# A change to a kernel

A Trainium2 kernel in raw Bass. Each change is traced through the code before it is run; then its result is given, and at the end why.

## The inputs

The reference program's inputs, by name, type and shape:

~~~text
x: float32 [2, 512, 128]
ctx_1024: float32 [2, 154, 128]
mask_BxS2_bk0: bool [2, 154]
mask_BxS_ik0: int32 [2, 512]
L0_xattn_Wq: float32 [32, 128]
L0_xattn_bq: float32 [32]
L0_xattn_Wk: float32 [32, 128]
L0_xattn_bk: float32 [32]
L0_xattn_Wo: float32 [128, 1024]
L0_xattn_bo: float32 [128]
L0_ffn_ln1_w: float32 [128]
L0_ffn_ln1_b: float32 [128]
L0_ffn_ln2_w: float32 [128]
L0_ffn_ln2_b: float32 [128]
L0_ffn_conv_w: float32 [128, 1, 3]
L0_ffn_attn_w: float32 [128, 384]
L0_ffn_proj_w: float32 [128, 128]
L0_ffn_router_w: float32 [128, 4]
L0_ffn_expert_wv: float32 [4, 128, 1024]
L0_ffn_expert_proj: float32 [4, 512, 128]
L1_xattn_Wq: float32 [128, 1024]
L1_xattn_Wkv: float32 [128, 2048]
L1_xattn_Wout: float32 [1024, 128]
L1_xattn_bout: float32 [128]
L1_ffn_Win: float32 [128, 64]
L1_ffn_bin_: float32 [64]
L1_ffn_W1: float32 [64, 16]
L1_ffn_b1: float32 [64, 16]
L1_ffn_W2: float32 [64, 16]
L1_ffn_b2: float32 [64]
L1_ffn_Wout: float32 [64, 128]
L1_ffn_bout: float32 [128]
~~~

## The kernel

This version passes the check below. Parts that the changes do not touch are left out, as marked.

~~~python
from contextlib import ExitStack
import numpy as np
import concourse.bass as bass
from concourse import mybir
F32 = mybir.dt.float32
BF16 = mybir.dt.bfloat16
I32 = mybir.dt.int32
U8 = mybir.dt.uint8
ALU = mybir.AluOpType
ACT = mybir.ActivationFunctionType
AX = mybir.AxisListType
P = 128
B, T, D = 2, 512, 128
QT = T // P
NT = B * QT
KEYS = 154
KM, KR = 128, 26
KPAD = 160
HA, HDA = 8, 4
HB, HDB = 16, 8
# ... lines 21 to 32 stand in the diff
SPLIT = 9 * HDB
SHIFT = SPLIT + 3
HG = 4
(V_LN1W, V_LN1B, V_LN2W, V_LN2B, V_CONV, V_W1, V_B1, V_W2, V_BIN, V_B2, V_BQ, V_BK, V_HM) = (
    0, 1, 2, 3, 4, 7, 15, 23, 31, 32, 33, 34, 35)
V_N = 43
R_BO, R_BOUT1, R_BOUT2, R_RANK, R_N = 0, 1, 2, 3, 4
class Own:
    def __init__(self, eng, sem):
        self.eng, self.sem, self.n = eng, sem, 0
# ... lines 43 to 45 left out
    def wait(self):
        self.eng.wait_ge(self.sem, self.n)
class Carve:
    def __init__(self, tensor):
        self.t, self.at = tensor, 0
    def f32(self, cols, rows=P):
        a = self.t[0:rows, self.at:self.at + cols]
        self.at += cols
        return a
    def bf16(self, cols, rows=P):
        return self.f32(cols // 2, rows).bitcast(BF16)
def program(nc, t_in, out):
    ctx = ExitStack()
    with ctx:
        def sb(name, shape, dt=F32):
            return ctx.enter_context(nc.sbuf_tensor(name, shape, dt))
        def sem(name):
            return ctx.enter_context(nc.semaphore(name))
        X = sb("X", [P, NT, D])
        U = sb("U", [P, NT, D])
        XN = sb("XN", [P, NT, D])
        XT = sb("XT", [P, B, T])
        HT = sb("HT", [P, B, T + 2])
        HC2 = sb("HC2", [P, B, T])
        vec = sb("vec", [P, V_N])
        rowv = sb("rowv", [P, R_N, D])
        cst = sb("cst", [P, 3, P])
        cstb = sb("cstb", [P, 3, P], BF16)
        cossin = sb("cossin", [P, 2, T])
        ctxT = sb("ctxT", [P, B, KPAD])
        ones = sb("ones", [P, P])
        onesb = sb("onesb", [P, P], BF16)
# ... lines 78 to 84 left out
        mraw = sb("mraw", [P, 2, GH])
        umax = sb("umax", [P, 2, GH])
        usum = sb("usum", [P, 3, GH])
        urec = sb("urec", [P, 3, GH])
# ... lines 89 to 114 left out
        assert c.at <= 7632
# ... lines 116 to 118 left out
        yn = c.f32(QT * D).rearrange("p (t d) -> p t d", t=QT)
        yT = c.f32(T).rearrange("p (t q) -> p t q", t=QT)
        BIGW = 22000
        big = sb("big", [P, BIGW])
        c = Carve(big)
# ... lines 124 to 145 stand in the diff
        for b in range(B):
            ks.append(c.bf16(HB * T, SHIFT).rearrange("p (h t) -> p h t", h=HB))
            qs.append(c.bf16(HB * T, SHIFT).rearrange("p (h t) -> p h t", h=HB))
        at = c.at
# ... lines 150 to 152 left out
        assert c.at <= BIGW, c.at
        c.at = at
# ... lines 155 to 158 left out
        c.at = HB * T - E * FC * D
        pj = c.f32(E * FC * D).rearrange("p (e f d) -> p e f d", e=E, f=FC)
        c.at = HB * T
# ... lines 162 to 164 left out
        c.at = 3 * UW + 4 * BLK * P
# ... lines 166 to 169 left out
        PS = ctx.enter_context(nc.psum_tensor("PS", [P, 8, 512], F32))
        scr_qk = nc.dram_tensor("scr_qk", (B, 2, SPLIT, HB, T), BF16, kind="Internal").ap()
        scr_m = nc.dram_tensor("scr_m", (B, 3, HB * QT * P), BF16, kind="Internal").ap()
        F_UNIT = (3, 6, 9)
# ... lines 174 to 188 left out
        PREC = list(prec_jobs())
# ... lines 190 to 195 left out
        ld_a, ld_wq, ld_wo, ld_mask, ld_vec, ld_cst, ld_rows, ld_c, ld_b, ld_moe, ld_d = (sem(n) for n in (
            "ld_a", "ld_wq", "ld_wo", "ld_mask", "ld_vec", "ld_cst", "ld_rows", "ld_c", "ld_b", "ld_moe", "ld_d"))
        zeroed = sem("zeroed")
        zeroedB = sem("zeroedB")
        zeroedC = sem("zeroedC")
        LNS = ("a", "u", "b", "m", "c", "d")
        ln_var = {n: sem(f"ln_var_{n}") for n in LNS}
        ln_rstd = {n: sem(f"ln_rstd_{n}") for n in LNS}
# ... lines 204 to 212 stand in the diff
        unit_exp = {s: sem(f"unit_exp_{s}") for s in "AC"}
        unit_rec = {s: sem(f"unit_rec_{s}") for s in "AC"}
        unit_norm = {s: sem(f"unit_norm_{s}") for s in "AC"}
        unit_turned = {s: sem(f"unit_turned_{s}") for s in "AC"}
        unit_PT = {s: sem(f"unit_PT_{s}") for s in "AC"}
        tile_mm = {s: sem(f"tile_mm_{s}") for s in "AC"}
        tile_added = {s: sem(f"tile_added_{s}") for s in "AC"}
# ... lines 220 to 240 left out
            "s_in_mm", "s_in_ready", "relu_ready", "ffn_mm", "ffn_added"))
        stored = sem("stored")
        own_dve = sem("own_dve")
# ... lines 244 to 250 stand in the diff
        PART_PIECES = ((0, 1), (3, 4), (2,))
        LAST = 2
        J_JOIN = GH - 2
# ... lines 254 to 260 left out
        S_MAX = (64 - M_MERGE) // 2
        S_TAIL = 17
        S_LN = 21
# ... lines 264 to 271 stand in the diff
            k = 2 * (m - M_MERGE)
            return [((j,), 5 + (k + j) % 3, s1_mm, s1_max, k + j + 1) for j in range(2)]
        def av_bank(b, g):
            return 4 + g % 2 if b else 4
        ident = cst[:, 0, :]
        identb, mask_qk, mask_kq = cstb[:, 0, :], cstb[:, 1, :], cstb[:, 2, :]
        block = ctx.enter_context(nc.Block())
        @block.sync
# ... lines 280 to 298 stand in the diff
            sp.wait_ge(zeroed, Z_WOUT)
            for j in range(2):
                sp.dma_start(woutZ[64 * j:64 * j + 64, :, j, :],
# ... lines 302 to 309 left out
            sp.wait_ge(tile_mm["A"], NT)
            for b in range(B):
                sp.dma_start(ks[b][SPLIT:SHIFT].rearrange("r h t -> r (h t)").rearrange("r (n p) -> r n p", p=P),
                             onesb[0:3].unsqueeze(1).to_broadcast([3, HB * T // P, P])).then_inc(ones_ready, 16)
            for b in range(B):
                for a in range(3):
                    sp.wait_ge(part_ready[b], a + 1)
                    sp.dma_start(scr_qk[b, 1].rearrange("(x y d) h t -> y (d h) x t", x=3, y=3)[a],
                                 P3[:, 1, a, :].unsqueeze(1).to_broadcast([P, 3, T])).then_inc(scr_written[b], 16)
                    sp.dma_start(scr_qk[b, 0].rearrange("(x y d) h t -> x (d h) y t", x=3, y=3)[a],
                                 P3[:, 0, a, :].unsqueeze(1).to_broadcast([P, 3, T])).then_inc(scr_written[b], 16)
# ... lines 321 to 335 left out
            for k, ((lo, hi), _) in enumerate(PIECES):
                sp.wait_ge(ffn_added, k + 1)
                sp.dma_start(out.rearrange("b (t p) d -> p (b t) d", p=P)[:, lo:hi, :], X[:, lo:hi, :]).then_inc(stored, 16)
# ... lines 339 to 350 stand in the diff
            def ln_rsqrt(name, seqs=range(B), tiles=None):
                for b in seqs:
                    pool.wait_ge(ln_var[name], b + 1)
                    s = slice(*(tiles or (b * QT, b * QT + QT)))
                    pool.tensor_tensor(rstd[:, s], ve[:, s], minus_half[:, s], ALU.pow).then_inc(ln_rstd[name], 1)
            def unit_norms(st, between={}):
                for u in range(UNITS[st]):
                    if u in between:
                        between[u]()
                    pool.wait_ge(unit_rec[st], u + 1)
# ... lines 361 to 364 left out
                    pool.tensor_tensor(pn[:, 0:GH * P].rearrange("p (h k) -> p h k", h=GH),
                                       Pt[u % 3][:, :, 0:KM], r.to_broadcast([P, GH, KM]), ALU.mult).then_inc(unit_norm[st], 1)
                    pool.tensor_tensor(pn[:, GH * P:BLK * P].rearrange("p (h k) -> p h k", h=GH)[:, :, 0:KR],
                                       Pt[u % 3][:, :, KM:KEYS], r.to_broadcast([P, GH, KR]), ALU.mult).then_inc(unit_norm[st], 1)
            ln_rsqrt("a")
            pool.memset(woutZ, 0.0).then_inc(zeroed, 1)
            pool.memset(ones[:], 1.0).then_inc(zeroed, 1)
            pool.memset(HT[:, :, 0:2], 0.0).then_inc(zeroed, 1)
            pool.memset(kz, 0.0).then_inc(zeroed, 1)
# ... lines 374 to 376 left out
            pool.wait_ge(tile_mm["A"], NT)
# ... lines 378 to 382 left out
            pool.tensor_tensor(qk, qk, P3[:, :, 0, :], ALU.subtract).then_inc(part_step, 1)
# ... lines 384 to 386 left out
            pool.tensor_tensor(P3[:, :, 2, :], qk, P3[:, :, 1, :], ALU.subtract).then_inc(part_ready[1], 1)
# ... lines 388 to 400 left out
            pool.memset(PN[0][:, GH * P:BLK * P], 0.0).then_inc(zeroedC, 1)
            def second_blocks():
                pool.wait_ge(unit_norm["C"], 2)
                pool.wait_ge(moe_mm, E * B)
                pool.memset(PN[1][:, GH * P:BLK * P], 0.0).then_inc(zeroedC, 1)
# ... lines 406 to 411 left out
        def _(dve):
            own = Own(dve, own_dve)
            tile = lambda n: slice(n, n + 1)
            def ln_stats(name, src, b, ready, tiles=None):
                ready()
                lo, hi = tiles or (b * QT, b * QT + QT)
                for n in range(lo, hi):
                    own(dve.bn_stats(stats[:, n, :], src[:, n, :]))
                own.wait()
                for n in range(lo, hi):
                    own(dve.bn_aggr(mv[:, n, :], stats[:, n, :]))
                own.wait()
                s = slice(lo, hi)
                dve.tensor_scalar(ve[:, s], mv[:, s, 1], EPS, None, ALU.add).then_inc(ln_var[name], 1)
            def ln_apply(name, src, dst, b, tiles=None):
                dve.wait_ge(ln_rstd[name], b + 1)
# ... lines 428 to 435 stand in the diff
                        add_tile(st, (u - 4) // PER[st])
                    if u < n_u:
                        for k, (h0, h1) in enumerate(BANK_HEADS):
                            dve.wait_ge(scores_mm[st], 3 * u + k + 1)
                            s = PS[:, k, 0:(h1 - h0) * KEYS].rearrange("p (h k) -> p h k", h=h1 - h0)
                            own(dve.tensor_reduce(mraw[:, u % 2, h0:h1], s, AX.X, ALU.max))
                        own.wait()
                        sc = bias(u)
                        own(dve.tensor_scalar(umax[:, u % 2, :], mraw[:, u % 2, :], sc, None, op0))
                    if u >= 1:
                        v = u - 1
                        dve.wait_ge(unit_exp[st], v + 1)
                        dve.reciprocal(urec[:, v % 3, :], usum[:, v % 3, :]).then_inc(unit_rec[st], 1)
                    if u < n_u:
                        own.wait()
                        if u >= 3:
                            dve.wait_ge(unit_norm[st], 2 * (u - 2))
                        for k, (h0, h1) in enumerate(BANK_HEADS):
                            s = PS[:, k, 0:(h1 - h0) * KEYS].rearrange("p (h k) -> p h k", h=h1 - h0)
                            dve.scalar_tensor_tensor(
                                Pt[u % 3][:, h0:h1, :], s, sc,
                                umax[:, u % 2, h0:h1].unsqueeze(2).to_broadcast([P, h1 - h0, KEYS]),
                                op0, ALU.subtract).then_inc(unit_shift[st], 1)
                    if u in between:
# ... lines 460 to 494 stand in the diff
                own.wait()
            def constants():
# ... lines 497 to 499 left out
                dve.tensor_copy(cstb[:], cst[:]).then_inc(consts_ready, 1)
                own(dve.tensor_copy(rowbias[:], maskx[:]))
                own.wait()
                own(dve.tensor_scalar(rowbias[:], rowbias[:], -1.0, 1.0, ALU.mult, ALU.add))
# ... lines 504 to 510 stand in the diff
                ln_stats("u", X, b, lambda: dve.wait_ge(tile_added["A"], QT * b + QT))
            def ln_b_stats(b):
                ln_apply("u", X, U, b)
                ln_stats("b", U, b, lambda: dve.wait_ge(ln_norm["u"], QT * b + QT))
            def convolve(b):
                dve.wait_ge(ln_T["b"], b + 1)
                dve.wait_ge(zeroed, Z_ALL)
                h = HT[:, b, :]
                o = HC2[:, b, :]
                own(dve.tensor_scalar(o, h[:, 0:T], vec[:, V_CONV:V_CONV + 1], None, ALU.mult))
                own.wait()
                own(dve.scalar_tensor_tensor(o, h[:, 1:T + 1], vec[:, V_CONV + 1:V_CONV + 2], o, ALU.mult, ALU.add))
                own.wait()
                dve.scalar_tensor_tensor(o, h[:, 2:T + 2], vec[:, V_CONV + 2:V_CONV + 3], o,
                                         ALU.mult, ALU.add).then_inc(conv_ready, 1)
            def rotate(b):
                dve.wait_ge(ld_b, 64)
                for s in range(2):
                    dve.wait_ge(qkv_mm, 4 * b + 2 * s + 2)
                    own(dve.tensor_tensor(qk[:, s], PS[:, 3 + 2 * s, :], cossin[:, 0], ALU.mult))
                    own(dve.tensor_tensor(tsin[:, s], PS[:, 4 + 2 * s, :], cossin[:, 1], ALU.mult))
                own.wait()
                dve.tensor_tensor(qk, qk, tsin, ALU.add).then_inc(qk_ready, 1)
            def split_first():
# ... lines 535 to 537 left out
                own(dve.tensor_tensor(qk, qk, P3[:, :, 0, :], ALU.subtract))
                own.wait()
# ... lines 540 to 546 stand in the diff
            convolve(0)
            add_tile("A", NT - 1)
            ln_u_stats(1)
            rotate(0)
            split_first()
            ln_b_stats(1)
# ... lines 553 to 555 left out
            def split_maxima(b):
# ... lines 557 to 559 left out
                own.wait()
                own(dve.tensor_copy(nm3[:, b, 0], nmf[:, 0]))
                own.wait()
                own(dve.tensor_tensor(nmf[:, 1], nmf[:, 0], nm3[:, b, 0], ALU.subtract))
                own.wait()
                own(dve.tensor_copy(nm3[:, b, 1], nmf[:, 1]))
                own.wait()
                dve.tensor_tensor(nm3[:, b, 2], nmf[:, 1], nm3[:, b, 1], ALU.subtract).then_inc(m_split, 1)
            def maximum(m):
                b, n = divmod(m, 32)
                hp, qt = divmod(n, QT)
                for heads, bank, mm_done, max_done, count in max_parts(m):
# ... lines 572 to 574 left out
                    dve.tensor_reduce(mB[:, b, h:h + k, qt], PS[:, bank:bank + k, 0:(qt + 1) * P],
                                      AX.X, ALU.max).then_inc(max_done, 1)
# ... lines 577 to 582 left out
            def normalise_outputs(b):
                for qt in range(QT):
# ... lines 585 to 588 left out
                    own.wait()
                    if b:
                        dve.wait_ge(yT_mm, b)
                    dve.tensor_tensor(yn[:, qt].rearrange("p (h d) -> p h d", h=HB), yv[:, :, 0:HDB],
                                      rB[:, n % 2, :].unsqueeze(2).to_broadcast([P, HB, HDB]), ALU.mult).then_inc(y_norm, 1)
            def add_attention(b):
                dve.wait_ge(proj_mm, b + 1)
                s = slice(QT * b, QT * b + QT)
                dve.tensor_tensor(U[:, s, :], PS[:, 5, :].rearrange("p (t d) -> p t d", t=QT), U[:, s, :],
                                  ALU.add).then_inc(attn_added, 1)
            def x_plus_u(b):
                s = slice(QT * b, QT * b + QT)
                own(dve.tensor_tensor(X[:, s, :], X[:, s, :], U[:, s, :], ALU.add))
                own.wait()
            def route(b):
# ... lines 604 to 609 left out
                own.wait()
                own(dve.tensor_tensor(lg[:, 1, s], lg[:, 0, s], mx[:, 0, s].unsqueeze(2).to_broadcast([P, QT, E]), ALU.is_equal))
                own.wait()
                own(dve.tensor_tensor(lg[:, 2, s], lg[:, 1, s],
                                      rowv[:, R_RANK, 0:QT * E].rearrange("p (n e) -> p n e", e=E), ALU.mult))
                own.wait()
# ... lines 616 to 670 left out
            for k in range(2, E * B * FC):
# ... lines 672 to 682 left out
                elif k == 5 * FC:
                    ln_stats("c", X, 0, lambda: dve.wait_ge(moe_added, QT * E))
# ... lines 685 to 688 left out
            def ln_c_stats():
                ln_stats("c", X, 1, lambda: dve.wait_ge(moe_added, QT * E * B))
# ... lines 691 to 699 left out
            units("C", lambda u: rowbias[:, tile(u // 2)], {
# ... lines 701 to 704 left out
                2 * QT + 3: lambda: ln_stats("d", X, 0, lambda: dve.wait_ge(tile_added["C"], QT)),
# ... lines 706 to 723 left out
            def add_last(b):
                for k in PART_PIECES[b]:
                    (lo, hi), bank = PIECES[k]
                    dve.wait_ge(ffn_mm, k + 1)
                    dve.tensor_tensor(X[:, lo:hi, :], PS[:, bank, 0:(hi - lo) * D].rearrange("p (t d) -> p t d", d=D),
                                      X[:, lo:hi, :], ALU.add).then_inc(ffn_added, 1)
            add_tile("C", NT - 2)
            ln_stats("d", X, 1, lambda: dve.wait_ge(tile_added["C"], NT - 1), PARTS[1])
# ... lines 732 to 734 left out
            add_tile("C", NT - 1)
            ln_stats("d", X, 2, lambda: dve.wait_ge(tile_added["C"], NT), PARTS[2])
# ... lines 737 to 746 left out
        def _(act):
            def copy(dst, src, scale=1.0):
                return act.activation(dst, src, ACT.Copy, scale=scale)
# ... lines 750 to 759 stand in the diff
                    if u >= 2:
# ... lines 761 to 769 stand in the diff
                            i = act.activation(Pt[u % 3][:, h, :], Pt[u % 3][:, h, :], ACT.Exp,
                                               accum_out=usum[:, u % 3, h:h + 1])
                        i.then_inc(unit_exp[st], 1)
                    if u in between:
                        between[u]()
# ... lines 775 to 789 stand in the diff
                    act.wait_ge(preC_mm, n + 1)
                    bank = fold_bank(n)
                    if kind == "k":
                        if n == 0:
                            act.wait_ge(zeroed, Z_ALL)
                        for j in range(2):
                            r = slice(64 * j, 64 * j + 64)
                            copy(kz[r, i % 2, j, :], PS[r, bank, 0:B * KEYS], float(HDC) ** -0.5).then_inc(preC_act, 1)
                    elif kind == "v":
                        copy(vT[:, i % 4, :], PS[:, bank, 0:B * KPAD]).then_inc(preC_act, 1)
                    elif kind == "kk":
                        copy(kkC[:, :, i * KEYS:(i + 1) * KEYS],
                             PS[:, bank, 0:B * KEYS].rearrange("p (b k) -> p b k", b=B)).then_inc(preC_act, 1)
                    elif kind == "vw":
                        g, b = i
                        copy(vwCm[:, b, 512 * g:512 * g + 512], PS[:, bank, :]).then_inc(preC_act, 1)
                    elif kind == "vr":
                        g, b = i
                        copy(vwCr[:, b, g, :], PS[:, bank, 0:D]).then_inc(preC_act, 1)
                    else:
                        copy(XN[:, QT * i:QT * i + QT, :].rearrange("p t d -> p (t d)"), PS[:, bank, :]).then_inc(preC_act, 1)
# ... lines 811 to 822 stand in the diff
            copy_C(F_UNIT[1], F_LN)
            ln_out("b", HT[:, :, 2:T + 2], *ln1, seqs=(1,))
            copy_C(F_LN, len(PREC))
            act.wait_ge(scr_written[B - 1], 16 * 6)
            def turn_outputs(b):
                act.wait_ge(yT_mm, b + 1)
                copy(yT[:].rearrange("p t q -> p (t q)"), PS[:, LN_BANK, :]).then_inc(yT_ready, 1)
            ln2 = (vec[:, V_LN2W:V_LN2W + 1], vec[:, V_LN2B:V_LN2B + 1])
            for n in range(B * 4 * QT * 2):
# ... lines 832 to 837 left out
                act.activation(PTb[:, slot:slot + 2, 0:w], PS[:, 2 * pair:2 * pair + 2, 0:w], ACT.Exp,
                               scale=float(HDB) ** -0.5).then_inc(st_exp, 1)
# ... lines 840 to 852 left out
            def ln_d_out(b):
                lo, hi = PARTS[b]
                act.wait_ge(ln_turned["d"], b + 1)
                copy(XT[:].rearrange("p b t -> p (b t)")[:, lo * P:hi * P], PS[:, LN_BANK, 0:(hi - lo) * P]).then_inc(ln_T["d"], 1)
            def inner_input(b):
                lo, hi = PARTS[b]
                act.wait_ge(s_in_mm, b + 1)
                act.activation(sT[:, lo * P:hi * P], PS[:, S_BANK[b], 0:(hi - lo) * P], ACT.Identity,
                               bias=vec[:, V_BIN:V_BIN + 1]).then_inc(s_in_ready, 1)
                act.wait_ge(s_in_ready, b + 1)
            def inner_units(b, js):
                c = slice(PARTS[b][0] * P, PARTS[b][1] * P)
                for j in js:
                    act.activation(RJ[:, j, c], sT[:, c], ACT.Relu, scale=vec[:, V_W1 + j:V_W1 + j + 1],
                                   bias=vec[:, V_B1 + j:V_B1 + j + 1]).then_inc(relu_ready, 1)
# ... lines 868 to 881 left out
        def _(pe):
            def mm(o, lhsT, rhs, start=True, stop=True):
# ... lines 884 to 894 stand in the diff
                for u in range(n_u + 3):
# ... lines 896 to 913 stand in the diff
                        b = n // QT
# ... lines 915 to 927 stand in the diff
                    if 2 <= u <= n_u + 1:
                        v = u - 2
                        pe.wait_ge(unit_norm[st], 2 * v + 2)
                        if v >= 1:
                            pe.wait_ge(unit_PT[st], v)
                        elif st == "A":
                            pe.wait_ge(preA_act, len(PREA))
# ... lines 935 to 941 stand in the diff
                        between[u]()
# ... lines 943 to 958 stand in the diff
                            g, j = divmod(h, 4)
# ... lines 960 to 965 stand in the diff
                    done.append(done[-1] + k)
                for n in range(n0, n1):
                    kind, i, _ = PREC[n]
# ... lines 969 to 975 stand in the diff
                    elif 3 <= n < F_LATE:
                        pe.wait_ge(preC_act, done[n - 2])
                    elif n >= F_LATE + 2:
                        pe.wait_ge(preC_act, done[n - 1])
                    if kind == "kk":
                        pe.wait_ge(preC_act, done[1 + PREC.index(("k", i // 2, 2))])
                    elif kind in ("vw", "vr"):
                        pe.wait_ge(preC_act, done[1 + PREC.index(("v", 2 * i[0] + 1, 1))])
                    if kind == "k":
                        q = mm(PS[:, bank, 0:B * KEYS], wkC[:, i * P:i * P + P], ctxT[:, :, 0:KEYS])
                    elif kind == "v":
                        q = mm(PS[:, bank, 0:B * KPAD], wvC[:, i * P:i * P + P], ctxT[:])
                    elif kind == "kk":
                        q = mm(PS[:, bank, 0:B * KEYS], wqT[:, i // 2, :], kz[:, (i // 2) % 2, i % 2, :])
                    elif kind == "vw":
                        g, b = i
                        for c in range(2):
                            q = mm(PS[:, bank, 256 * c:256 * c + 256], vT[:, (2 * g + c) % 4, b * KPAD:b * KPAD + KM],
                                   woutZ[:, 2 * g + c])
                    elif kind == "vr":
                        g, b = i
                        for j in range(4):
                            c = 2 * g + j // 2
                            q = mm(PS[32 * j:32 * j + 32, bank, 0:D], vT[:, c % 4, b * KPAD + KM:b * KPAD + KPAD],
                                   woutZ[:, c, j % 2, :])
                    else:
                        pe.wait_ge(conv_ready, i + 1)
# ... lines 1003 to 1026 stand in the diff
                pe.wait_ge(conv_ready, b + 1)
                if b:
                    pe.wait_ge(qk_ready, b)
                else:
                    pe.wait_ge(tile_added["A"], NT)
                for s in range(4):
                    mm(PS[:, 3 + s, :], aqkv[:, s, :], HC2[:, b, :]).then_inc(qkv_mm, 1)
# ... lines 1034 to 1042 left out
            pe.wait_ge(consts_ready, 1)
            def turn_maxima(b):
# ... lines 1045 to 1047 left out
                pe.transpose(PS[0:HB * QT, 6, 0:P], mB[:, b].rearrange("p h t -> p (h t)"), ident).then_inc(m_turned, 1)
# ... lines 1049 to 1258 left out
def _layout(a):
    f32 = np.float32
    vec = np.zeros((P, V_N), f32)
# ... lines 1262 to 1269 left out
        vec[r, V_BIN] = a["L1_ffn_bin_"]
        vec[r, V_B2] = a["L1_ffn_b2"]
# ... lines 1272 to 1292 left out
def kernel(**inputs):
# ... lines 1294 to 1297 left out
    t_in = {k[3:]: nc.dram_tensor(k, a.shape, mybir.dt.from_np(a.dtype), kind="ExternalInput").ap()
# ... lines 1299 to 1303 left out
~~~

## The check

Each version is built for the chip and then run in the instruction-level simulator with its race detector on. The run must end, and the outputs must be finite and agree with the reference within bounds. A version can fail by a data race, a semaphore race, a deadlock, NaN or inf, wrong values, a read of memory that it has not written, or a refusal by the build. The simulator fills memory that was never written with NaN and refuses most reads of bytes that still belong to an earlier tile.

## Change 1, to the kernel above

~~~diff
--- before.py
+++ after.py
@@ -21,12 +21,15 @@
 HC, HDC = 16, 64
 GH = 8
 BANK_HEADS = ((0, 3), (3, 6), (6, 8))
+ROW0 = 4
+TURNED = 4 * 8 - ROW0
 UW = GH * KEYS
 BLK = GH + GH // 4
 E, FF = 4, 512
 FC = FF // P
 NEG = -1.0e30
 EPS = 1.0e-5
+LEAST = -3.0e38
 MASK_NEG = 1.0e6
 M1 = 64
 ROWS = 96
@@ -124,22 +127,18 @@
         Pt = [c.f32(UW).rearrange("p (h k) -> p h k", h=GH) for _ in range(3)]
         PN = [c.f32(BLK * P) for _ in range(2)]
         PT = [c.f32(BLK * P).rearrange("p (n q) -> p n q", n=BLK) for _ in range(2)]
-        kkA = c.f32(B * UW).rearrange("p (b n) -> p b n", b=B)
+        K4 = c.f32(B * 2 * KEYS).rearrange("p (b j k) -> p b j k", b=B, j=2)
+        Q4 = c.f32(B * T).rearrange("p (b t) -> p b t", b=B)
         vwAm = c.f32(B * HA * D).rearrange("p (b n) -> p b n", b=B)
         vwAr = c.f32(B * 2 * D).rearrange("p (b g o) -> p b g o", b=B, g=2)
         woT = c.f32(HA * D)
-        KzA = c.f32(B * UW, ROWS).rearrange("p (b h k) -> p b h k", b=B, h=HA)
-        KTA = c.f32(B * KEYS, HA * HDA).rearrange("p (b k) -> p b k", b=B)
-        wqA = c.f32(D, ROWS)
-        wkTA = c.f32(HA * HDA)
-        bqA = c.f32(HA, HA * HDA)
-        browb = c.bf16(B * UW).rearrange("p (h b k) -> p h b k", h=HA, b=B)
-        bias8 = c.f32(B * KEYS, HA)
-        rest8 = c.f32(B * KEYS, HA)
-        part8 = c.bf16(3 * B * KEYS, HA).rearrange("p (a b k) -> p a b k", a=3, b=B)
-        mrow = c.f32(B * KEYS, HA)
-        mask_words = c.f32(B * KEYS // 4, HA).bitcast(I32)
-        masku = mask_words.bitcast(U8)
+        wk3 = c.f32(3 * HA * HDA)
+        wq3 = c.f32(3 * HA * HDA)
+        wqA = c.f32(D, HA * HDA)
+        own4 = c.f32(4)
+        e4, s4, b4, r4 = c.f32(1), c.f32(1), c.f32(1), c.f32(1)
+        mask_words = c.f32(B * KEYS // 4).bitcast(I32)
+        masku = mask_words.bitcast(U8).rearrange("p (b k) -> p b k", b=B)
         assert c.at <= BIGW, c.at
         c = Carve(big)
         ks, qs = [], []
@@ -204,9 +203,9 @@
         ln_norm = {n: sem(f"ln_norm_{n}") for n in LNS}
         ln_turned = {n: sem(f"ln_turned_{n}") for n in LNS if n != "u"}
         ln_T = {n: sem(f"ln_T_{n}") for n in LNS if n != "u"}
-        preA_mm, preA_act, ktA_ready = sem("preA_mm"), sem("preA_act"), sem("ktA_ready")
-        bqA_ready, bias8_mm = sem("bqA_ready"), sem("bias8_mm")
-        kzA_ready, part8_ready, brow_ready, consts_ready = sem("kzA_ready"), sem("part8_ready"), sem("brow_ready"), sem("consts_ready")
+        preA_mm, preA_act = sem("preA_mm"), sem("preA_act")
+        ld_own, k4_mm, k4_ready, wq_mm, wq_ready = sem("ld_own"), sem("k4_mm"), sem("k4_ready"), sem("wq_mm"), sem("wq_ready")
+        s4_ready, q4_mm, q4_ready, consts_ready = sem("s4_ready"), sem("q4_mm"), sem("q4_ready"), sem("consts_ready")
         preC_mm, preC_act = sem("preC_mm"), sem("preC_act")
         scores_mm = {s: sem(f"scores_mm_{s}") for s in "AC"}
         unit_shift = {s: sem(f"unit_shift_{s}") for s in "AC"}
@@ -244,7 +243,12 @@
         UNITS = {"A": NT, "C": 2 * NT}
         PER = {"A": 1, "C": 2}
         LN_BANK = 7
-        Z_EARLY, Z_WOUT, Z_ALL = 8, 9, 12
+        Q4_BANK = (2, 7)
+        LN_B_BANK = (3, LN_BANK)
+        T_BANK = {"A": 4, "C": 3}
+        OUT_BANK = {"A": 7, "C": 6}
+        SHIFTS = {"A": 2, "C": 3}
+        Z_OWN, Z_CTX, Z_E, Z_EARLY, Z_WOUT, Z_ALL = 1, 2, 7, 11, 12, 15
         PARTS = ((0, QT), (QT, NT - 1), (NT - 1, NT))
         S_BANK = (7, 1, 0)
         PIECES = (((0, 2), 2), ((2, 4), 3), ((7, 8), 6), ((4, 6), 4), ((6, 7), 5))
@@ -264,8 +268,7 @@
         K_LNM = 5
         K_LNC = 5 * FC + 6
         U_LNC, U_LND = 5, 2 * QT + 6
-        PREA = ([("kk", 0, k) for k in range(3)] + [("vw", 0, k) for k in range(2)] + [("kk", 1, k) for k in range(3)]
-                + [("vr", 0, 0)] + [("vw", 1, k) for k in range(2)] + [("vr", 1, 0)])
+        PREA = [(kind, b, k) for b in range(B) for kind, k in (("vw", 0), ("vw", 1), ("vr", 0))]
         def max_parts(m):
             if m < M_MERGE:
                 return [((0, 1), 2 * (m % 3), s_mm, s_max, m + 1)]
@@ -280,19 +283,14 @@
         def _(sp):
             i = t_in
             sp.dma_start(ctxT[:, :, 0:KEYS], i["ctxT"]).then_inc(ld_a, 16)
-            sp.dma_start(wkTA, i["A_WkT"]).then_inc(ld_a, 16)
+            sp.dma_start(wk3.rearrange("p (r n) -> p r n", r=3),
+                         i["A_WkT"].unsqueeze(1).to_broadcast([P, 3, HA * HDA])).then_inc(ld_a, 16)
+            sp.dma_start(wqA, i["A_Wq"]).then_inc(ld_wq, 16)
+            sp.dma_start(cst[:], i["consts"]).then_inc(ld_cst, 16)
+            sp.dma_start(mask_words, i["mask_keys"].to_broadcast([P, B * KEYS // 4])).then_inc(ld_mask, 16)
             sp.dma_start(vec[:], i["vec"]).then_inc(ld_vec, 16)
-            sp.wait_ge(zeroed, 1)
-            sp.dma_start(wqA[0:HA * HDA], i["A_Wq"]).then_inc(ld_wq, 16)
-            sp.dma_start(cst[:], i["consts"]).then_inc(ld_cst, 16)
-            sp.dma_start(mask_words, i["mask_keys"].to_broadcast([HA, B * KEYS // 4])).then_inc(ld_mask, 16)
             sp.dma_start(rowv[:], i["rows"].unsqueeze(0).to_broadcast([P, R_N, D])).then_inc(ld_rows, 16)
             sp.dma_start(maskx[:], i["mask_x"]).then_inc(ld_rows, 16)
-            sp.wait_ge(zeroed, Z_EARLY)
-            sp.wait_ge(part8_ready, 1)
-            for a in range(3):
-                sp.dma_start(browb[32 * a:32 * a + 1].rearrange("p h b k -> p h (b k)"),
-                             part8[:, a].rearrange("p b k -> p (b k)")).then_inc(brow_ready, 16)
             sp.dma_start(wkC, i["C_Wk"]).then_inc(ld_c, 16)
             sp.dma_start(wvC, i["C_Wv"]).then_inc(ld_c, 16)
             sp.dma_start(wqT, i["C_WqT"].rearrange("(c p) d -> p c d", p=P)).then_inc(ld_c, 16)
@@ -339,12 +337,14 @@
             sp.wait_ge(stored, 16 * len(PIECES))
         @block.gpsimd
         def _(pool):
-            pool.memset(wqA, 0.0).then_inc(zeroed, 1)
+            pool.memset(own4, 0.0).then_inc(zeroed, 1)
             pool.memset(ctxT[:, :, KEYS:KPAD], 0.0).then_inc(zeroed, 1)
-            pool.memset(KzA, 0.0).then_inc(zeroed, 1)
+            pool.memset(e4, 0.0).then_inc(zeroed, 1)
+            pool.wait_ge(zeroed, 3)
+            for g in range(4):
+                pool.memset(e4[32 * g:32 * g + 1], 1.0).then_inc(zeroed, 1)
             pool.memset(minus_half[:], -0.5).then_inc(zeroed, 1)
             pool.memset(onesb[:], 1.0).then_inc(zeroed, 1)
-            pool.memset(browb, 0.0).then_inc(zeroed, 1)
             for r in range(2):
                 pool.memset(PN[r][:, GH * P:BLK * P], 0.0).then_inc(zeroed, 1)
             pool.wait_ge(zeroed, Z_EARLY)
@@ -428,8 +428,32 @@
                 for n in range(*(tiles or (b * QT, b * QT + QT))):
                     dve.tensor_scalar(dst[:, n, :], src[:, n, :], mv[:, n, 0:1], rstd[:, tile(n)],
                                       ALU.subtract, ALU.mult).then_inc(ln_norm[name], 1)
+            def units_A(between={}):
+                for u in range(NT + 1):
+                    if u < NT:
+                        s = PS[:, 0:4, 0:2 * KEYS].rearrange("p g (j k) -> p g j k", j=2)
+                        dve.wait_ge(scores_mm["A"], 4 * (u + 1))
+                        own(dve.tensor_reduce(mraw[:, u % 2, :].rearrange("p (g j) -> p g j", j=2), s, AX.X, ALU.max))
+                        own.wait()
+                        own(dve.tensor_scalar(umax[:, u % 2, :], mraw[:, u % 2, :], LEAST, None, ALU.max))
+                        own.wait()
+                        if u >= 3:
+                            dve.wait_ge(unit_norm["A"], 2 * (u - 2))
+                        for k in range(2):
+                            m = umax[:, u % 2, 4 * k:4 * k + 4].rearrange("p (g j) -> p g j", j=2)
+                            dve.scalar_tensor_tensor(
+                                Pt[u % 3][:, 4 * k:4 * k + 4, :].rearrange("p (g j) k -> p g j k", j=2), s[:, 2 * k:2 * k + 2], LEAST,
+                                m.unsqueeze(3).to_broadcast([P, 2, 2, KEYS]), ALU.max, ALU.subtract).then_inc(unit_shift["A"], 1)
+                    if u >= 1:
+                        v = u - 1
+                        dve.wait_ge(unit_exp["A"], v + 1)
+                        dve.reciprocal(urec[:, v % 3, :], usum[:, v % 3, :]).then_inc(unit_rec["A"], 1)
+                    if u >= 4:
+                        add_tile("A", u - 4)
+                    if u in between:
+                        between[u]()
             def units(st, bias, between={}):
-                op0 = ALU.max if st == "A" else ALU.add
+                op0 = ALU.add
                 n_u = UNITS[st]
                 for u in range(n_u + 1):
                     if u >= 4 and (u - 4) % PER[st] == PER[st] - 1:
@@ -460,35 +484,26 @@
                         between[u]()
             def add_tile(st, n):
                 dve.wait_ge(tile_mm[st], n + 1)
-                dve.tensor_tensor(X[:, n, :], PS[:, 6, 0:D], X[:, n, :], ALU.add).then_inc(tile_added[st], 1)
+                dve.tensor_tensor(X[:, n, :], PS[:, OUT_BANK[st], 0:D], X[:, n, :], ALU.add).then_inc(tile_added[st], 1)
             for b in range(B):
                 ln_stats("a", X, b, lambda: dve.wait_ge(ld_x[b], 16))
-            dve.wait_ge(ld_vec, 16)
-            dve.tensor_scalar(bqA, vec[0:32, V_HM:V_HM + HA], vec[0:32, V_BQ:V_BQ + 1], None, ALU.mult).then_inc(bqA_ready, 1)
-            dve.wait_ge(preA_mm, 1)
-            dve.tensor_scalar(KTA, PS[0:32, 0, 0:B * KEYS].rearrange("p (b k) -> p b k", b=B),
-                              vec[0:32, V_BK:V_BK + 1], None, ALU.add).then_inc(ktA_ready, 1)
-            dve.wait_ge(ktA_ready, 1)
-            dve.wait_ge(zeroed, 3)
-            def keys_by_head(b):
-                dve.tensor_tensor(KzA[0:HA * HDA, b], KTA[:, b:b + 1, :].to_broadcast([32, HA, KEYS]),
-                                  vec[0:32, V_HM:V_HM + HA].unsqueeze(2).to_broadcast([32, HA, KEYS]),
-                                  ALU.mult).then_inc(kzA_ready, 1)
-            keys_by_head(0)
-            dve.wait_ge(ld_mask, 16)
-            own(dve.tensor_scalar(mrow, masku, NEG, None, ALU.mult))
-            own.wait()
-            dve.wait_ge(bias8_mm, 1)
-            own(dve.scalar_tensor_tensor(bias8, PS[0:HA, 1, 0:B * KEYS], 0.5, mrow, ALU.mult, ALU.add))
-            own.wait()
-            parts = part8.rearrange("p a b k -> p a (b k)")
-            own(dve.tensor_copy(parts[:, 0], bias8))
-            own.wait()
-            own(dve.tensor_tensor(rest8, bias8, parts[:, 0], ALU.subtract))
-            own.wait()
-            own(dve.tensor_copy(parts[:, 1], rest8))
-            own.wait()
-            dve.tensor_tensor(parts[:, 2], rest8, parts[:, 1], ALU.subtract).then_inc(part8_ready, 1)
+            dve.wait_ge(ld_own, 16 * 8)
+            dve.wait_ge(zeroed, Z_E)
+            dve.tensor_scalar(s4, e4, -0.5, 0.5, ALU.mult, ALU.add).then_inc(s4_ready, 1)
+            dve.scalar_tensor_tensor(b4, own4[:, 0:1], 0.5, e4, ALU.mult, ALU.add).then_inc(s4_ready, 1)
+            own(dve.tensor_scalar(r4, e4, NEG, None, ALU.mult))
+            dve.wait_ge(wq_mm, 1)
+            dve.tensor_copy(wq3.rearrange("p (r n) -> p r n", r=3),
+                            PS[:, 1, 0:HA * HDA].unsqueeze(1).to_broadcast([P, 3, HA * HDA])).then_inc(wq_ready, 1)
+            def keys_by_head():
+                dve.wait_ge(k4_mm, 1)
+                dve.wait_ge(ld_mask, 16)
+                for j in range(2):
+                    own(dve.tensor_scalar(K4[:, :, j, :], PS[:, 0, 0:B * KEYS].rearrange("p (b k) -> p b k", b=B),
+                                          own4[:, 1:2], own4[:, 2 + j:3 + j], ALU.add, ALU.mult))
+                own.wait()
+                for j in range(2):
+                    dve.scalar_tensor_tensor(K4[:, :, j, :], masku, r4, K4[:, :, j, :], ALU.mult, ALU.add).then_inc(k4_ready, 1)
             def x_plus(b, row):
                 s = slice(QT * b, QT * b + QT)
                 own(dve.tensor_tensor(X[:, s, :], X[:, s, :], row.unsqueeze(1).to_broadcast([P, QT, D]), ALU.add))
@@ -504,7 +519,7 @@
                 own.wait()
                 own(dve.tensor_scalar(rowbias[:], rowbias[:], -MASK_NEG, None, ALU.mult))
             ln_apply("a", X, XN, 0)
-            keys_by_head(1)
+            keys_by_head()
             ln_apply("a", X, XN, 1)
             dve.wait_ge(ln_norm["a"], NT)
             def ln_u_stats(b):
@@ -540,7 +555,7 @@
                 dve.tensor_copy(P3[:, :, 1, :], qk).then_inc(part_ready[0], 1)
                 dve.wait_ge(part_ready[0], 2)
                 dve.tensor_tensor(P3[:, :, 2, :], qk, P3[:, :, 1, :], ALU.subtract).then_inc(part_ready[0], 1)
-            units("A", lambda u: -3.0e38, {0: constants, NT - 1: lambda: ln_u_stats(0), NT: lambda: ln_b_stats(0)})
+            units_A({0: constants, NT - 1: lambda: ln_u_stats(0), NT: lambda: ln_b_stats(0)})
             add_tile("A", NT - 3)
             ln_apply("b", U, XN, 0)
             add_tile("A", NT - 2)
@@ -750,10 +765,11 @@
             def ln_out(name, dst, w=None, bias=None, seqs=range(B)):
                 for b in seqs:
                     act.wait_ge(ln_turned[name], b + 1)
+                    bank = LN_B_BANK[b] if name == "b" else LN_BANK
                     if w is None:
-                        copy(dst[:, b, :], PS[:, LN_BANK, :]).then_inc(ln_T[name], 1)
+                        copy(dst[:, b, :], PS[:, bank, :]).then_inc(ln_T[name], 1)
                     else:
-                        act.activation(dst[:, b, :], PS[:, LN_BANK, :], ACT.Identity,
+                        act.activation(dst[:, b, :], PS[:, bank, :], ACT.Identity,
                                        scale=w, bias=bias).then_inc(ln_T[name], 1)
             def units(st, between={}):
                 for u in range(UNITS[st] + 2):
@@ -761,9 +777,9 @@
                         v = u - 2
                         act.wait_ge(unit_turned[st], v + 1)
                         copy(PT[v % 2].rearrange("p n q -> p (n q)"),
-                             PS[:, 3:6, :].rearrange("p k n -> p (k n)")[:, 0:BLK * P]).then_inc(unit_PT[st], 1)
+                             PS[:, T_BANK[st]:T_BANK[st] + 3, :].rearrange("p k n -> p (k n)")[:, 0:BLK * P]).then_inc(unit_PT[st], 1)
                     if u < UNITS[st]:
-                        act.wait_ge(unit_shift[st], 3 * u + 3)
+                        act.wait_ge(unit_shift[st], SHIFTS[st] * (u + 1))
                         if u >= 3:
                             act.wait_ge(unit_rec[st], u - 2)
                         for h in range(GH):
@@ -775,15 +791,16 @@
             def copy_A(m0, m1):
                 for m in range(m0, m1):
                     kind, b, k = PREA[m]
-                    bank = 3 + m % 3
-                    act.wait_ge(preA_mm, 1 + m + 1)
-                    if kind == "kk":
-                        h0, h1 = BANK_HEADS[k]
-                        copy(kkA[:, b, h0 * KEYS:h1 * KEYS], PS[:, bank, 0:(h1 - h0) * KEYS], 0.5).then_inc(preA_act, 1)
-                    elif kind == "vw":
+                    bank = 4 + m % 3
+                    act.wait_ge(preA_mm, m + 1)
+                    if kind == "vw":
                         copy(vwAm[:, b, 512 * k:512 * k + 512], PS[:, bank, :]).then_inc(preA_act, 1)
                     else:
                         copy(vwAr[:, b].rearrange("p g o -> p (g o)"), PS[:, bank, 0:2 * D]).then_inc(preA_act, 1)
+            def queries_A(b):
+                act.wait_ge(s4_ready, 2)
+                act.wait_ge(q4_mm, b + 1)
+                act.activation(Q4[:, b, :], PS[:, Q4_BANK[b], :], ACT.Identity, scale=s4, bias=b4).then_inc(q4_ready, 1)
             def copy_C(n0, n1):
                 for n in range(n0, n1):
                     kind, i, _ = PREC[n]
@@ -811,12 +828,18 @@
             x_t = t_in["x"].rearrange("b (t p) d -> p b t d", p=P)
             for b in range(B):
                 act.dma_start(X[:, QT * b:QT * b + QT, :], x_t[:, b]).then_inc(ld_x[b], 16)
+            act.wait_ge(zeroed, Z_OWN)
+            for g in range(4):
+                r = slice(32 * g + ROW0, 32 * g + ROW0 + 8)
+                act.dma_start(own4[r, 0:2], t_in["vec"][8 * g:8 * g + 8, V_BQ:V_BQ + 2]).then_inc(ld_own, 16)
+                act.dma_start(own4[r, 2:4], t_in["vec"][8 * g:8 * g + 8, V_HM + 2 * g:V_HM + 2 * g + 2]).then_inc(ld_own, 16)
             act.dma_start(woT, t_in["A_WoT"]).then_inc(ld_wo, 16)
+            ln_out("a", XT, seqs=(0,))
+            queries_A(0)
+            ln_out("a", XT, seqs=(1,))
+            queries_A(1)
             copy_A(0, 3)
-            ln_out("a", XT, seqs=(0,))
-            copy_A(3, 7)
-            ln_out("a", XT, seqs=(1,))
-            units("A", {0: lambda: copy_A(7, 10), 1: lambda: copy_A(10, len(PREA)), NT: lambda: copy_C(0, F_UNIT[0]),
+            units("A", {0: lambda: copy_A(3, len(PREA)), NT: lambda: copy_C(0, F_UNIT[0]),
                         NT + 1: lambda: copy_C(F_UNIT[0], F_UNIT[1])})
             ln1 = (vec[:, V_LN1W:V_LN1W + 1], vec[:, V_LN1B:V_LN1B + 1])
             ln_out("b", HT[:, :, 2:T + 2], *ln1, seqs=(0,))
@@ -884,11 +907,12 @@
                 return pe.matmul(o, lhsT, rhs, start=start, stop=stop)
             def turn(name, src, seqs=range(B)):
                 for b in seqs:
+                    bank = LN_B_BANK[b] if name == "b" else LN_BANK
                     pe.wait_ge(ln_norm[name], QT * b + QT)
                     if b:
                         pe.wait_ge(ln_T[name], b)
                     for t in range(QT):
-                        i = pe.transpose(PS[:, LN_BANK, t * P:t * P + P], src[:, QT * b + t, :], ident)
+                        i = pe.transpose(PS[:, bank, t * P:t * P + P], src[:, QT * b + t, :], ident)
                     i.then_inc(ln_turned[name], 1)
             def units(st, kk, vwm, vwr, between={}):
                 n_u, per = UNITS[st], PER[st]
@@ -896,18 +920,22 @@
                     if u < n_u:
                         n, hg = divmod(u, per)
                         b, t = divmod(n, QT)
-                        if t == 0 and hg == 0:
-                            pe.wait_ge(ln_T["a" if st == "A" else "c"], b + 1)
-                        for k, (h0, h1) in enumerate(BANK_HEADS):
-                            w = (h1 - h0) * KEYS
-                            at = hg * UW + h0 * KEYS
-                            o = PS[:, k, 0:w]
+                        if st == "A":
+                            pe.wait_ge(q4_ready, b + 1)
                             if u >= 1:
-                                pe.wait_ge(unit_shift[st], 3 * (u - 1) + k + 1)
-                            i = mm(o, XT[:, b, t * P:t * P + P], kk[:, b, at:at + w], stop=st == "C")
-                            if st == "A":
-                                i = mm(o, onesb[:], browb[:, h0:h1, b, :], start=False)
-                            i.then_inc(scores_mm[st], 1)
+                                pe.wait_ge(unit_shift["A"], 2 * u)
+                            for g in range(4):
+                                r = slice(32 * g, 32 * g + 32)
+                                mm(PS[:, g, 0:2 * KEYS], Q4[r, b, t * P:t * P + P], K4[r, b]).then_inc(scores_mm["A"], 1)
+                        else:
+                            if t == 0 and hg == 0:
+                                pe.wait_ge(ln_T["c"], b + 1)
+                            for k, (h0, h1) in enumerate(BANK_HEADS):
+                                w = (h1 - h0) * KEYS
+                                at = hg * UW + h0 * KEYS
+                                if u >= 1:
+                                    pe.wait_ge(unit_shift["C"], 3 * (u - 1) + k + 1)
+                                mm(PS[:, k, 0:w], XT[:, b, t * P:t * P + P], kk[:, b, at:at + w]).then_inc(scores_mm["C"], 1)
                     if u >= 3:
                         v = u - 3
                         n, hg = divmod(v, per)
@@ -915,13 +943,15 @@
                         pe.wait_ge(unit_PT[st], v + 1)
                         if hg == 0 and n >= 1:
                             pe.wait_ge(tile_added[st], n)
+                        elif st == "A":
+                            pe.wait_ge(q4_ready, B)
                         for k in range(BLK):
                             if k < GH:
                                 h = GH * hg + k
                                 w = vwm[:, b, h * D:h * D + D]
                             else:
                                 w = vwr[:, b, 2 * hg + k - GH, :]
-                            i = mm(PS[:, 6, 0:D], PT[v % 2][:, k, :], w,
+                            i = mm(PS[:, OUT_BANK[st], 0:D], PT[v % 2][:, k, :], w,
                                    start=hg == 0 and k == 0, stop=hg == per - 1 and k == BLK - 1)
                         if hg == per - 1:
                             i.then_inc(tile_mm[st], 1)
@@ -935,7 +965,7 @@
                         else:
                             pe.wait_ge(moe_added, E * NT)
                         for k in range(BLK):
-                            i = pe.transpose(PS[:, 3 + k // 4, (k % 4) * P:(k % 4) * P + P],
+                            i = pe.transpose(PS[:, T_BANK[st] + k // 4, (k % 4) * P:(k % 4) * P + P],
                                              PN[v % 2][:, k * P:k * P + P], ident)
                         i.then_inc(unit_turned[st], 1)
                     if u in between:
@@ -943,16 +973,11 @@
             def fold_A(m0, m1):
                 for m in range(m0, m1):
                     kind, b, k = PREA[m]
-                    bank = 3 + m % 3
+                    bank = 4 + m % 3
+                    pe.wait_ge(ld_wo, 16)
                     if m >= 3:
                         pe.wait_ge(preA_act, m - 2)
-                    if kind == "kk":
-                        h0, h1 = BANK_HEADS[k]
-                        pe.wait_ge(kzA_ready, b + 1)
-                        pe.wait_ge(ld_wq, 16)
-                        i = mm(PS[:, bank, 0:(h1 - h0) * KEYS], wqA, KzA[:, b, h0:h1, :])
-                    elif kind == "vw":
-                        pe.wait_ge(ld_wo, 16)
+                    if kind == "vw":
                         i = mm(PS[:, bank, :], ctxT[:, b, 0:KM], woT[:, 512 * k:512 * k + 512])
                     else:
                         for h in range(HA):
@@ -960,6 +985,12 @@
                             i = mm(PS[32 * j:32 * j + 32, bank, g * D:g * D + D], ctxT[:, b, KM:KPAD],
                                    woT[:, h * D:h * D + D])
                     i.then_inc(preA_mm, 1)
+            def by_group(w):
+                return bass.AP(w.tensor, w.offset + TURNED, [list(w.ap[0]), [8, 4], [1, 32]])
+            def queries_A(b):
+                pe.wait_ge(wq_ready, 1)
+                pe.wait_ge(ln_T["a"], b + 1)
+                mm(PS[:, Q4_BANK[b], :], by_group(wq3), XT[:, b, :]).then_inc(q4_mm, 1)
             def fold_C(n0, n1):
                 done = [0]
                 for kind, i, k in PREC:
@@ -969,7 +1000,7 @@
                     bank = fold_bank(n)
                     if n == 0:
                         pe.wait_ge(ld_c, 80)
-                        pe.wait_ge(unit_shift["A"], 3 * NT)
+                        pe.wait_ge(unit_shift["A"], SHIFTS["A"] * NT)
                     if n == F_LATE:
                         pe.wait_ge(ln_T["b"], B)
                         pe.wait_ge(qk_ready, B)
@@ -1003,24 +1034,23 @@
                         for t in range(QT):
                             q = mm(PS[:, bank, t * P:t * P + P], HC2[:, i, t * P:t * P + P], aqkv[:, 4, :])
                     q.then_inc(preC_mm, 1)
-            pe.wait_ge(zeroed, 2)
+            pe.wait_ge(zeroed, Z_CTX)
             pe.wait_ge(ld_a, 32)
-            mm(PS[0:32, 0, 0:B * KEYS], wkTA, ctxT[:, :, 0:KEYS]).then_inc(preA_mm, 1)
-            pe.wait_ge(ktA_ready, 1)
-            mm(PS[0:HA, 1, 0:B * KEYS], bqA, KTA.rearrange("p b k -> p (b k)")).then_inc(bias8_mm, 1)
-            fold_A(0, 3)
+            mm(PS[:, 0, 0:B * KEYS], by_group(wk3), ctxT[:, :, 0:KEYS]).then_inc(k4_mm, 1)
             pe.wait_ge(ld_cst, 16)
+            pe.wait_ge(ld_wq, 16)
+            pe.transpose(PS[:, 1, 0:HA * HDA], wqA, ident[0:HA * HDA, 0:HA * HDA]).then_inc(wq_mm, 1)
             turn("a", XN, (0,))
-            pe.wait_ge(preA_act, 3)
-            pe.wait_ge(brow_ready, 48)
+            queries_A(0)
+            pe.wait_ge(k4_ready, 2)
             def first_gap():
-                fold_A(3, 7)
                 turn("a", XN, (1,))
-                fold_A(7, 10)
+                queries_A(1)
+                fold_A(0, 3)
             def second_gap():
                 fold_C(F_UNIT[0], F_UNIT[1])
                 turn("b", XN, (0,))
-            units("A", kkA, vwAm, vwAr, {0: first_gap, 1: lambda: fold_A(10, len(PREA)), NT: lambda: fold_C(0, F_UNIT[0]),
+            units("A", None, vwAm, vwAr, {0: first_gap, 1: lambda: fold_A(3, len(PREA)), NT: lambda: fold_C(0, F_UNIT[0]),
                                          NT + 1: second_gap,
                                          NT + 2: lambda: fold_C(F_UNIT[1], F_UNIT[2])})
             def queries_keys(b):
~~~

### Trace

1. The diff, hunk by hunk.
   - Constants: adds `ROW0`, `TURNED = 28` and `LEAST`.
   - `big` carve: `K4`, `Q4`, `wk3`, `wq3`, `own4`, `e4`, `s4`, `b4`, `r4` and a 128-row mask replace `kkA`, `KzA`, `browb` and the bias buffers.
   - Semaphores: `ld_own`, `k4_*`, `wq_*`, `s4_ready`, `q4_*` replace the old set.
   - Banks: `Q4_BANK`, `LN_B_BANK`, `T_BANK`, `OUT_BANK`; counts `SHIFTS` and `Z_*`; `PREA` falls to 6 jobs.
   - SP: loads reordered, three waits and the `browb` DMAs removed.
   - Pool: new memsets.
   - DVE: `units_A`, a new prologue, `add_tile` by bank; the prologue's `ld_vec` wait is removed.
   - ACT: `own4` DMAs, `queries_A`, bank choices.
   - PE: four row-tile score matmuls, `by_group`, `queries_A`, `fold_A` on banks 4 to 6.

2. `zeroed` counts. `own4` 1, ctx pad 2, `e4` 3, four rows 7, `minus_half` 8, `onesb` 9, two PN 11, `woutZ` 12, `ones` 13, HT 14, kz 15. These equal `Z_OWN`, `Z_CTX`, `Z_E`, `Z_EARLY`, `Z_WOUT` and `Z_ALL`. The `e4` row writes follow `pool.wait_ge(zeroed, 3)`, which closes the write-after-write, and their start partitions are 0, 32, 64 and 96.

3. Does `by_group` stay inside its 96 columns and pick the right ones? Output column 32g+i reads 28+8g+i. The largest is 28+24+31 = 83. At i=4..11 the index modulo 32 is 8g..8g+7, the channels of heads 2g and 2g+1. `own4` is loaded at rows 32g+4..32g+11 from vec rows 8g..8g+7, with columns BQ, BK and the two head masks. It matches.

4. Arithmetic of the scores. Outside the eight rows `own4` is 0, so K4 there is (k+0)*0 = 0. At row 32g, `s4` = 0 and `b4` = 1, so Q4 = 1, and K4 = mask * NEG. At the eight rows Q4 = 0.5q + 0.5bq, the scale for HDA = 4. Each head j sees only its own four rows. The product is the old score plus the mask, finite. Four eight-row pairs of DMAs give 128 on `ld_own`, equal to `16 * 8`.

5. New operands. `wqA` [32,128] transposed with a 32×32 identity fills PS[:,1,0:32]; DVE copies it three times into `wq3`. Score matmuls use row tiles 0, 32, 64, 96 and write banks 0, 1, 2, 3, 308 columns each. The Trainium skill's PSUM page warns about different row tiles in one bank; here each has its own bank.

6. Is the new `scalar_tensor_tensor` legal with three free dimensions and an immediate? Input strides are (512,154,1), whose last two merge to 308 contiguous; the output is wholly contiguous; the maxima are (2,1,0), whose first two merge. Every operand can reduce to two free dimensions. Whether the builder does that is not shown, so a small risk of refusal remains.

7. Prologue banks. Bank 0 is read by the two `own` K4 operations, `own.wait()` follows, then `k4_ready` reaches 2, which PE awaits before scores. Bank 1 is freed by `wq_ready`. Bank 2 holds queries 0, freed by `pe.wait_ge(q4_ready, b + 1)`. Bank 7 holds turn a0, turn a1 after `ln_T["a"]` 1, then queries 1 after 2, then tile 0's output after `pe.wait_ge(q4_ready, B)`. `fold_A` uses 4, 5, 6 and the first P transposes wait for `preA_act` 6. All ordered.

8. Main loop. At u=1 PE waits `unit_shift` 2, at u=7 14; DVE gives two per unit, ACT waits 2(u+1). Both readers of the score banks precede the second increment. At u=3 DVE waits `unit_norm` 2 before refilling Pt[0]. `urec` at v=7 replaces unit 4's, covered by the wait for 10 at u=7.

9. Could moving `add_tile` to after the reciprocal deadlock? DVE trip 5 adds tile 1, needing `tile_mm` 2 from PE trip 4. PE trip 4 first writes scores, then waits `tile_added` 1, which DVE supplies in trip 4 after consuming those scores. Trip 7 adds tile 3, so `ln_u_stats(0)` sees 4. In the tail, PE trips 8, 9, 10 need 5, 6, 7 additions; DVE supplies them by trip 8, `NT - 3` and `NT - 2`. No cycle.

10. LN b. Turn b0 goes to bank 3; scores there are finished because `fold_C` waited `unit_shift` 16 and `ln_norm["b"]` is later. Turn b1 goes to bank 7 after `ln_norm["b"]` 8, behind `tile_added` 8. `queries_keys(0)` rewrites bank 3 after `conv_ready` 1, which follows `ln_T["b"]` 1. `fold_bank` is left out.

11. Carve: PT ends at word 8816 and the new A data ends at 8816+616+1024+2048+512+1024+96+96+128+4+4+77 = 14445, under 22000. The carve starting at `3 * UW + 4 * BLK * P` has its lines left out, so an overlap with the moved `vwAm` cannot be judged.

12. Who now orders the readers of `vec` after its load? SP issues `sp.dma_start(vec[:], i["vec"]).then_inc(ld_vec, 16)`. The printed code had one wait for it, `dve.wait_ge(ld_vec, 16)`, in the DVE prologue, and the diff deletes it with `bqA`. The new prologue reads `own4`, loaded directly from DRAM, so it needs no wait itself. Later readers do: ACT's `ln_out("b", HT[:, :, 2:T + 2], *ln1, seqs=(0,))` takes scale and bias from `vec`, and `convolve` reads `vec[:, V_CONV:V_CONV + 1]` after only `ln_T["b"]` and `zeroed`.

13. Could another wait carry it? ACT's printed path to that `ln_out` waits on `zeroed`, `ln_turned`, `s4_ready`, `q4_mm`, `preA_mm`, `unit_*`, `preC_mm`: none of it on `ld_vec`. Earlier these inherited DVE's wait through the semaphores DVE incremented. DVE's `ld_own` belongs to other DMAs. Whether completion of `ld_rows`, issued after vec on the same queue, would prove it is left open here: the Trainium skill's DMA page says completion is not FIFO per issuing engine. Three lines of `constants` and some Pool lines are left out and could hold such a wait, though with the prologue wait in place none was needed.

14. Weighing. Head grouping, bank moves, counts and slot reuse hold where printed. The likely fault is a race between the vec DMA's write and ACT's first `ln_out("b")` read, with `convolve` behind it. In time the load is long finished, so values would be right and only the race detector would object. The forecast is a data race on `vec`, with the left-out lines and the detector's treatment of one queue as the main doubt.

Verdict before the run: it fails with a data race (chance of passing: 40 in 100).

### Result

The version was refused by the build.

~~~text
AssertionError: matmul: the stationary operand (lhsT) lowers to [[22000, 128], [8, 4], [1, 32]], which must be a [K, M] pattern with exactly one free dimension (got 3 dims including the partition dim); slice or rearrange lhsT so its free dims merge (the compiler back end: "RHS AP can only have one free dimension")
  line 1331, in kernel: program(nc, t_in, out)
  line 904, in program: @block.tensor
  line 1039, in _: mm(PS[:, 0, 0:B * KEYS], by_group(wk3), ctxT[:, :, 0:KEYS]).then_inc(k4_mm, 1)
  line 907, in mm: return pe.matmul(o, lhsT, rhs, start=start, stop=stop)
~~~

## Trying a fix

The message refuses `by_group(wk3)` as the stationary operand. Its dims are the partition dim `[22000, 128]` (`BIGW` words a row) and two free dims, `[8, 4]` and `[1, 32]`. They would merge only if the outer step were 32 * 1 = 32; it is 8, because the four 32-column windows overlap. The change set this off with the hand-built pattern in `by_group`. Step 3 checked its range and column choice, not its dim count. `queries_A` passes `by_group(wq3)` and would be refused too. A repair must give each matmul one free dim and still place window g on partitions 32g to 32g+31. Four matmuls over plain slices from `TURNED + 8 * g` do this without another buffer; the printed `vr` folds already use 32-column stationary slices and outputs at `32 * j`.

~~~diff
--- before.py
+++ after.py
@@ -986,10 +986,13 @@
                                    woT[:, h * D:h * D + D])
                     i.then_inc(preA_mm, 1)
-            def by_group(w):
-                return bass.AP(w.tensor, w.offset + TURNED, [list(w.ap[0]), [8, 4], [1, 32]])
+            def by_group(o, w, rhs):
+                for g in range(4):
+                    at = TURNED + 8 * g
+                    i = mm(o[32 * g:32 * g + 32], w[:, at:at + 32], rhs)
+                return i
             def queries_A(b):
                 pe.wait_ge(wq_ready, 1)
                 pe.wait_ge(ln_T["a"], b + 1)
-                mm(PS[:, Q4_BANK[b], :], by_group(wq3), XT[:, b, :]).then_inc(q4_mm, 1)
+                by_group(PS[:, Q4_BANK[b], :], wq3, XT[:, b, :]).then_inc(q4_mm, 1)
             def fold_C(n0, n1):
                 done = [0]
@@ -1037,5 +1040,5 @@
             pe.wait_ge(zeroed, Z_CTX)
             pe.wait_ge(ld_a, 32)
-            mm(PS[:, 0, 0:B * KEYS], by_group(wk3), ctxT[:, :, 0:KEYS]).then_inc(k4_mm, 1)
+            by_group(PS[:, 0, 0:B * KEYS], wk3, ctxT[:, :, 0:KEYS]).then_inc(k4_mm, 1)
             pe.wait_ge(ld_cst, 16)
             pe.wait_ge(ld_wq, 16)
~~~

Each slice is 32 contiguous columns, the last ending at 84 of 96, so both refused operands become legal. The four starts clear different quadrants of one bank. The increment sits on the last matmul, and matmuls complete in order, so `k4_mm` and `q4_mm` keep their counts. The risk lies behind the refusal: the lost `ld_vec` wait of steps 12 and 13 may show as a race, and the three-dim `scalar_tensor_tensor` may be refused. That leaves passing about even. Chance of passing: 52 in 100.

The patched version failed with a data race.

~~~text
RaceCondition: Serialization hazard (Pool instruction with Q7 core 0 writing SBUF partitions 32-47 then Pool instruction with Q7 core 2 writing SBUF partitions 32-47): the earlier instruction is Pool instruction #9 and engine Pool is only synchronized with Pool instructions through #7 when the current instruction issues; two Q7 cores both reading, or both writing, the same 16 SBUF partitions at the same time can corrupt data and hang the Pool engine (seen on trn2 hardware). Make the Pool engine wait for the earlier instruction's completion before it issues the current one.
Earlier instruction:
I-144 :  PL Memset out=[dt.float32@big_set+718364:[[22000, 1], [1, 1]]] mode=Const constant=1065353216  update:S[zeroed]++1
Current instruction:
I-147 :  PL Memset out=[dt.float32@minus_half_set:[[8, 128], [1, 8]]] mode=Const constant=3204448256  update:S[zeroed]++1
~~~

### A second try, on top of the first

The run shows the first cause and patch right: the build accepts the folds, and a hidden fault now shows. I-144 sets one word at offset 718364 = 32 * 22000 + 14364, which is `e4` at partition 32, the second row memset. Counted from its start partition, core 0 serves partitions 32-47 there. I-147, the 128-partition `minus_half` memset, serves them with core 2. The Pool wait for 3 covers only through #7, the full `e4` memset, so the rows, #9 among them, may still run. The change put the row memsets there; a wait for `Z_E`, the count 7 after all four, closes every such pair. Later printed startup memsets are full-height or wait further. The removed `ld_vec` wait, found by step 12, is put back as well: DVE waits for `ld_vec` again.

~~~diff
--- before.py
+++ after.py
@@ -344,4 +344,5 @@
             for g in range(4):
                 pool.memset(e4[32 * g:32 * g + 1], 1.0).then_inc(zeroed, 1)
+            pool.wait_ge(zeroed, Z_E)
             pool.memset(minus_half[:], -0.5).then_inc(zeroed, 1)
             pool.memset(onesb[:], 1.0).then_inc(zeroed, 1)
@@ -488,4 +489,5 @@
             for b in range(B):
                 ln_stats("a", X, b, lambda: dve.wait_ge(ld_x[b], 16))
+            dve.wait_ge(ld_vec, 16)
             dve.wait_ge(ld_own, 16 * 8)
             dve.wait_ge(zeroed, Z_E)
~~~

Seven increments precede the Pool wait in its own order, so it cannot deadlock, and no `zeroed` count moves. The `ld_vec` load is issued by SP with no wait before it, so the DVE wait ends; ACT inherits it through `ln_norm` and `ln_turned` before its first `vec` read. Doubt remains over the three-dim operands at run time, row-tile banks, and left-out carve lines that may overlap the moved `vwAm`. Passing is somewhat more likely than not. Chance of passing: 66 in 100.

The patched version passed the check.

The run confirms that neither the build nor the detector objects any longer; the patched version was not run on a chip. The folds and the Pool wait cure the two reported faults. The need of the restored `ld_vec` wait is not proven. With the added wait, Pool may no longer start the `minus_half` memset while the row memsets still run.

## Why change 1 failed

The message supplies the first rule, for a matmul without `perf_mode=DoubleRow` such as this one: lhsT is `[K, M]` with exactly one free dimension, so a pattern whose free dimensions do not merge into one is refused however valid its columns are. Before the change the printed lhsT operands were single runs of columns.

The second rule is that program order does not keep the Q7 cores apart, which the Trainium skill's GPSIMD page also says. A Pool operand's cores are counted from its start partition, so two instructions with different starts can put different cores on the same 16 partitions. The memsets at the head of the Pool block, before the change, all started at partition 0. Each group of 16 partitions therefore belonged to the same core in all of them, and they needed no wait between them on this account.

On a chip. The build refuses this version, so no program exists and nothing reaches a chip.

The trace in hindsight. Step 3 computed the columns of the pattern correctly but asked only whether it stayed inside its range and chose the right channels. Step 5, headed "New operands", tested the transpose and the row tiles and never the two new lhsT patterns. Step 6 applied the merging test to `scalar_tensor_tensor`; the same test on `by_group` would have shown that nothing merges. The printed code offered a prompt: apart from `by_group`, the printed `mm` calls pass a lhsT with one contiguous run of columns.

Step 2 noted the start partitions 0, 32, 64 and 96 of the row memsets and asked only about the wait in front of them. It did not ask which core each start puts to work, or what the next memset meets.

Steps 12 to 14 forecast a race on `vec` from the removed `dve.wait_ge(ld_vec, 16)`. The first two versions stopped at other faults, and the patched version has the wait back. The deletion was real, but absence in the printed lines was made into the main finding. The verdict in front of the run, a data race, named the wrong kind of failure: the build refused the version before any race could be looked for. Step 14 also said that the counts hold, without asking about the Pool memsets that the counts pass over. The carve end at 14445 recounts correctly.

To carry over. When a change hands `pe.matmul` a hand-built or overlapping lhsT pattern, check that its free dimensions merge into one (outer step equal to inner step times inner count), besides checking bounds and which columns it picks.
